# A change to a kernel

A Trainium2 kernel in raw Bass. Each change is traced through the code before it is run; then its result is given, and at the end why.

## The inputs

From the reference program:

~~~python
kernel_name = 'mk_macaron_d1_jaxref_r8_92c561'
_drawn_inputs = setup_inputs
def setup_inputs(seed: int=0):
    np.random.seed(seed)
    _w = jnp.asarray
    def _L0_attn_setup():
        import jax, jax.numpy as jnp
        import numpy as np
        B, L, D_INNER, N_STATE, DT_RANK = (2, 128, 256, 16, 64)
        key = jax.random.key(seed)
        k0, k1, k2, k3 = jax.random.split(key, 4)
        x = jax.random.normal(k0, (B, L, D_INNER), dtype=jnp.float32)
        W_x = jax.random.normal(k1, (DT_RANK + 2 * N_STATE, D_INNER), dtype=jnp.float32) * 0.02
        W_dt = jax.random.uniform(k2, (D_INNER, DT_RANK), minval=-0.1, maxval=0.1, dtype=jnp.float32)
        inv_dt_min = float(np.log(np.expm1(0.001)))
        inv_dt_max = float(np.log(np.expm1(0.1)))
        b_dt = jax.random.uniform(k3, (D_INNER,), minval=inv_dt_min, maxval=inv_dt_max, dtype=jnp.float32)
        A_log = jnp.log(jnp.broadcast_to(jnp.arange(1, N_STATE + 1, dtype=jnp.float32), (D_INNER, N_STATE)))
        D = jnp.ones((D_INNER,), dtype=jnp.float32)
        return {'x': x, 'W_x': W_x, 'W_dt': W_dt, 'b_dt': b_dt, 'A_log': A_log, 'D': D}
    _L0_attn_in = _L0_attn_setup()
    def _L0_ffn_setup():
        import jax, jax.numpy as jnp
        import numpy as np
        SEQ, BS, D, F, E = (128, 2, 256, 256, 8)
        key = jax.random.key(seed)
        ks = jax.random.split(key, 8)
        s = 0.02
        return {'hidden_states': jax.random.normal(ks[0], (SEQ, BS, D), jnp.float32), 'router_w': jax.random.normal(ks[1], (D, E), jnp.float32) * s, 'gate_w': jax.random.normal(ks[2], (E, D, F), jnp.float32) * s, 'up_w': jax.random.normal(ks[3], (E, D, F), jnp.float32) * s, 'down_w': jax.random.normal(ks[4], (E, F, D), jnp.float32) * s, 'shared_gate_w': jax.random.normal(ks[5], (D, F), jnp.float32) * s, 'shared_up_w': jax.random.normal(ks[6], (D, F), jnp.float32) * s, 'shared_down_w': jax.random.normal(ks[7], (F, D), jnp.float32) * s}
    _L0_ffn_in = _L0_ffn_setup()
    _d = {'L0_attn_x': _L0_attn_in['x'], 'L0_attn_W_x': _L0_attn_in['W_x'], 'L0_attn_W_dt': _L0_attn_in['W_dt'], 'L0_attn_b_dt': _L0_attn_in['b_dt'], 'L0_attn_A_log': _L0_attn_in['A_log'], 'L0_attn_D': _L0_attn_in['D'], 'L0_ffn_router_w': _L0_ffn_in['router_w'], 'L0_ffn_gate_w': _L0_ffn_in['gate_w'], 'L0_ffn_up_w': _L0_ffn_in['up_w'], 'L0_ffn_down_w': _L0_ffn_in['down_w'], 'L0_ffn_shared_gate_w': _L0_ffn_in['shared_gate_w'], 'L0_ffn_shared_up_w': _L0_ffn_in['shared_up_w'], 'L0_ffn_shared_down_w': _L0_ffn_in['shared_down_w']}
    _x0 = _d['L0_attn_x']
    _d['L0_attn_x'] = jax.random.normal(jax.random.fold_in(jax.random.key(seed), 1), (4, 512, 256), dtype=_x0.dtype)
    del _x0
    return _d
def setup_inputs(seed=0):
    import zlib
    import numpy as np
    out = dict(_drawn_inputs(seed))
    spreads = {'L0_attn_D': (1.0, 0.2)}
    factors = {'L0_attn_W_x': 4.722,
     'L0_attn_W_dt': 8.0,
     'L0_attn_b_dt': 7.197,
     'L0_attn_A_log': 6.79,
     'L0_ffn_router_w': 8.0,
     'L0_ffn_gate_w': 8.0,
     'L0_ffn_up_w': 8.0,
     'L0_ffn_down_w': 8.0,
     'L0_ffn_shared_gate_w': 4.54,
     'L0_ffn_shared_up_w': 4.483,
     'L0_ffn_shared_down_w': 4.482}
    for name, (base, spread) in spreads.items():
        noise = np.random.default_rng([zlib.crc32(name.encode()), seed]).standard_normal(out[name].shape)
        drawn = base * np.exp(spread * noise) if base else spread * noise
        out[name] = jnp.asarray(drawn.astype(out[name].dtype))
    for name, factor in factors.items():
        out[name] = (out[name] * factor).astype(out[name].dtype)
    return out
~~~

## The kernel

This version passes the check below. Parts that the changes do not touch are left out, as marked.

~~~python
from contextlib import ExitStack
import concourse.bass as bass
from concourse import mybir
ALU = mybir.AluOpType
ACT = mybir.ActivationFunctionType
AX = mybir.AxisListType
F32 = mybir.dt.float32
BF16 = mybir.dt.bfloat16
I32 = mybir.dt.int32
U32 = mybir.dt.uint32
P = 128
LN_EPS = 1e-5
def macaron_kernel(nc, x, w_xT, w_dtT, b_dt, a_log, d_skip, router_w, gate_w, up_w, down_w,
                   sh_gate_w, sh_up_w, sh_down_w, out):
    BATCH, L, D = x.shape
    E, _, F = gate_w.shape
    R = w_dtT.shape[0]
    N = a_log.shape[1]
    KC = D // P
    LT = L // P
    GT = BATCH * LT
    TOK = GT * P
    RUNS = 2
    NR = GT + E - 1
    WIDE = (D + 2, 2 * D + 2)
    XR = 7
    AHEAD = 3
    RING = 4
    TURNS = 3
    STATES = BATCH * N
    BY_DVE = (((2, 2, 2, 1, 1, 2, 2, 2, 0, 0, 0, 1, 0, 1, 0, 1),) + ((1, 1, 2, 1, 1, 2, 2, 2, 0, 0, 0, 1, 0, 1, 0, 1),) * 2
              + ((1, 1, 2, 1, 1, 1, 1, 0, 1, 1, 1, 0, 1, 1, 1, 1),))
    ROUTES = (4, 8, 13)
    DRAINS = (10, 16, 19)
    SHARED = E
    assert D == F == KC * P and L == 512 and GT == 16 and E == 8 and NR == 23 and N == 16
    x_rows = x.rearrange("b l d -> (b l) d").rearrange("(t p) d -> p t d", p=P)
    rows = [nc.dram_tensor(f"rows{r}", [TOK, WIDE[r]], F32, kind="Internal").ap() for r in range(RUNS)]
    row_tiles = [t.rearrange("(t p) w -> p t w", p=P) for t in rows]
    rest = nc.dram_tensor("rest", [TOK, D], F32, kind="Internal").ap()
    rest_tiles = rest.rearrange("(t p) d -> p t d", p=P)
    token_out = nc.dram_tensor("token_out", [TOK, D], F32, kind="Internal").ap()
    c_dram = nc.dram_tensor("c_dram", [BATCH, N, L], F32, kind="Internal").ap()
    out_flat = out.rearrange("b l d -> (b l) d")
    token_out_tiles = token_out.rearrange("(t p) d -> p t d", p=P)
    with ExitStack() as ctx:
        def sb(name, shape, dt=F32):
            return ctx.enter_context(nc.sbuf_tensor(name, shape, dt))
        def sem(name):
            return ctx.enter_context(nc.semaphore(name))
        x_sb = sb("x_sb", [P, GT, D])
        xn_no = sb("xn_no", [P, GT, D + 2])
        xnT = sb("xnT", [P, KC, TOK])
        w_gu = sb("w_gu", [P, KC, E + 1, 2 * F])
        w_dn = sb("w_dn", [P, KC, E + 1, D])
        w_rt = sb("w_rt", [P, KC, E])
# ... lines 57 to 66 left out
        before = sb("before", [P, P], BF16)
# ... lines 68 to 82 left out
        cand = sb("cand", [P, GT, E])
        first = sb("first", [P, GT])
        onehot = sb("onehot", [P, E, GT], BF16)
        score = sb("score", [P, 3, GT])
        upto = sb("upto", [P, E, GT])
        over = sb("over", [P, E, GT])
        n_tiles = sb("n_tiles", [P, E])
        tiles_upto = sb("tiles_upto", [P, E])
        ones_e = sb("ones_e", [P, E])
        start_e = sb("start_e", [P, 2, E])
        slot_m = sb("slot_m", [P, 4, E, GT])
        slot_f = sb("slot_f", [P, GT])
        place = sb("place", [P, 3, GT])
        row_f = sb("row_f", [P, 2, NR])
        row_token = sb("row_token", [P, NR], U32)
        past = slot_m[:, 0:2].rearrange("p c e i -> p (c e i)")[:, 0:NR * E].rearrange("p (j e) -> p j e", e=E)
        expert_f = sb("expert_f", [P, NR])
        expert = sb("expert", [P, NR], I32)
        w_exp = sb("w_exp", [P, KC, L])
        tt = sb("tt", [P, 2, 4, P])
        th = sb("th", [P, 2, F])
        q_sb = sb("q_sb", [P, 2, F])
        h_sb = sb("h_sb", [P, 2, F])
        y_sb = sb("y_sb", [P, 4, D])
        da = sb("da", [P, RING, KC, L])
        hs = sb("hs", [P, RING, KC, L])
        dbx_t = sb("dbx_t", [P, TURNS, LT, D])
        gs = sb("gs", [P, 2, KC, L])
        c_sb = sb("c_sb", [P, RING, L])
        xn = xn_no[:, :, 0:D]
        sh_th = hs[:, 0]
        sh_q = hs[:, 1]
        sh_h = gs
        xr = da[:].rearrange("p u k t -> p (u k t)")[:, 0:XR * WIDE[1]].rearrange("p (u w) -> p u w", u=XR)
        of_place = dbx_t[:, 0].rearrange("p i d -> p (i d)").bitcast(BF16).rearrange("p (i q) -> p i q", i=GT)
        here = dbx_t[:, 2].rearrange("p i d -> p (i d)")[:, 0:GT * NR].rearrange("p (i j) -> p i j", i=GT)
# ... lines 119 to 125 left out
        pair = [ctx.enter_context(nc.psum_tensor(f"bank{2 * i}", [P, 2, 512], F32)) for i in range(4)]
        bank = [pair[i // 2][:, i % 2, :] for i in range(8)]
        H = bank[0:2]
        T, Y = bank[2], bank[3]
        YA = bank[6:8]
        YS = bank[4:6]
        DBX = (pair[0], pair[2])
        YR = (Y, YS[0])
        SEQ = [b[:, 0:2 * NR].rearrange("p (c j) -> p c j", c=2) for b in (YA[0], T)]
        B_T = Y[:, 0:BATCH * LT * N].rearrange("p (b i n) -> p b i n", b=BATCH, i=LT)
        LG = [b.rearrange("p (i e) -> p i e", e=E) for b in (YS[0][:, 0:GT * E], Y[:, 256:256 + GT * E])]
        RANKS = (YS[1][:, 0:E * GT], Y[:, 0:E * GT])
        COUNTS = (YS[1][:, E * GT:2 * E * GT], Y[:, E * GT:2 * E * GT])
        x_in = [sem(f"x_in{b}") for b in range(BATCH)]
        small_in = sem("small_in")
        a_log_in = sem("a_log_in")
        router_in = sem("router_in")
        shared_in = sem("shared_in")
        experts_in = sem("experts_in")
        consts = sem("consts")
        pool_chain = sem("pool_chain")
        dve_chain = sem("dve_chain")
        ln_stats, ln_rstd, ln_xn, ln_tp, ln_xnT = (sem(f"ln_{s}") for s in ("stats", "rstd", "xn", "tp", "xnT"))
        rt_logits, rt_top, rt_exp, rt_onehot, rt_count, rt_read, rt_expert, rt_score, rt_place, rt_seq, rt_ids = (
            sem(f"rt_{s}") for s in ("logits", "top", "exp", "onehot", "count", "read", "expert", "score", "place", "seq",
                                     "ids"))
        sh_gu, sh_tanh, sh_mul, sh_hidden, sh_y, sh_x = (
            sem(f"sh_{s}") for s in ("gu", "tanh", "mul", "hidden", "y", "x"))
        ff_gu, ff_tanh, ff_mul, ff_hidden, ff_tp, ff_tpc, ff_y, ff_yc = (
            sem(f"ff_{s}") for s in ("gu", "tanh", "mul", "hidden", "tp", "tpc", "y", "yc"))
        ff_in = [sem(f"ff_in{u}") for u in range(XR)]
        rest_in = [sem(f"rest_in{u}") for u in range(XR)]
        ff_out = [sem(f"ff_out{u}") for u in range(4)]
        xn_out = sem("xn_out")
        rest_out = sem("rest_out")
        rows_full = sem("rows_full")
        xr_set = sem("xr_set")
        da_zero = sem("da_zero")
        back_in = [sem(f"back_in{b}") for b in range(BATCH)]
        back_x = sem("back_x")
        a_ready = sem("a_ready")
        pj_all, pj_copy, pj_bt, pj_btc, pj_z, pj_abs, pj_max, pj_exp, pj_w, pj_rest, pj_ln, pj_sum, pj_dt, pj_tp, pj_dtx = (
            sem(f"pj_{s}") for s in ("all", "copy", "bt", "btc", "z", "abs", "max", "exp", "w", "rest", "ln", "sum", "dt", "tp",
                                     "dtx"))
        c_rows = sem("c_rows")
        c_in = [sem(f"c_in{u}") for u in range(RING)]
        sc_da, sc_act, sc_dve, sc_dbx, sc_h, sc_g, sc_tp, sc_x = (
            sem(f"sc_{s}") for s in ("da", "act", "dve", "dbx", "h", "g", "tp", "x"))
        sc_last = sem("sc_last")
        def pj_bank(b, k):
            return YA[k] if b == 0 else T
        def turn_bank(c, q):
            return ((T, Y), (T, H[0] if q < 2 else T), (T, T))[c][q % 2]
        def shared_banks(r, b, fo):
            return (H[0], H[1]) if fo == 0 else (YS[0], YS[1]) if r == 1 or b == 3 else (T, Y)
        def hidden_rows(r, b):
            return sg_h if (r, b) == (0, 3) else sh_h[:, b % 2]
        def shared_out(r, q):
            return YA[q % 2] if r == 1 or q // 2 == 3 else YS[q % 2]
        def states_by(engine, s):
            return sum(engine in (("dve",) if v else ()) + (("act",) if v < LT else ()) for v in sum(BY_DVE, ())[0:s])
        def last_one(s):
            return s == STATES - 1
        def seq(b):
            return slice((b % 2) * L, (b % 2 + 1) * L)
        block = ctx.enter_context(nc.Block())
        def uses(u):
            return len(range(u, NR, 4))
        def xr_uses(u):
            return len(range(u, NR, XR))
        @block.sync
        def _(sp):
            def rows_of(b):
                return slice(b * LT, (b + 1) * LT)
            for b in range(BATCH):
                sp.dma_start(x_sb[:, rows_of(b), :], x_rows[:, rows_of(b), :]).then_inc(x_in[b], 16)
                if b == 0:
                    sp.dma_start(w_rt[:], router_w.rearrange("(k p) e -> p k e", p=P)).then_inc(router_in, 16)
            sp.dma_start(w_gu[:, :, SHARED, 0:F], sh_gate_w.rearrange("(k p) f -> p k f", p=P)).then_inc(shared_in, 16)
            sp.dma_start(w_gu[:, :, SHARED, F:], sh_up_w.rearrange("(k p) f -> p k f", p=P)).then_inc(shared_in, 16)
            sp.dma_start(w_dn[:, :, SHARED, :], sh_down_w.rearrange("(k p) f -> p k f", p=P)).then_inc(shared_in, 16)
            for k in range(KC):
                for w, lo in ((gate_w, 0), (up_w, F)):
                    sp.dma_start(w_gu[:, k, 0:E, lo:lo + F],
                                 w[:, k * P:(k + 1) * P, :].rearrange("e p f -> p e f")).then_inc(experts_in, 16)
                sp.dma_start(w_dn[:, k, 0:E, :],
                             down_w[:, k * P:(k + 1) * P, :].rearrange("e p f -> p e f")).then_inc(experts_in, 16)
            sp.dma_start(w_x[:], w_xT.rearrange("(k p) r -> p k r", p=P)).then_inc(small_in, 16)
            sp.dma_start(w_dt[:], w_dtT).then_inc(small_in, 16)
            sp.dma_start(b_sb[:], b_dt).then_inc(small_in, 16)
            sp.dma_start(d_sb[:], d_skip).then_inc(small_in, 16)
            sp.dma_start(a_in[:], a_log.rearrange("(k p) n -> p k n", p=P)).then_inc(a_log_in, 16)
            def xn_rows(r):
                sp.wait_ge(rt_score, r + 1)
                for b in range(BATCH):
                    sp.dma_start(row_tiles[0][:, rows_of(b), :], xn_no[:, rows_of(b), :]).then_inc(xn_out, 16)
                for b in range(BATCH if r == 1 else 0):
                    sp.dma_start(row_tiles[1][:, rows_of(b), 0:D + 2], xn_no[:, rows_of(b), :]).then_inc(rows_full, 16)
            def rest_rows(b):
                sp.wait_ge(sh_x, GT // 2 + LT // 2 * (b + 1))
                sp.dma_start(rest_tiles[:, rows_of(b), :], x_sb[:, rows_of(b), :]).then_inc(rest_out, 16)
                sp.dma_start(row_tiles[1][:, rows_of(b), D + 2:], x_sb[:, rows_of(b), :]).then_inc(rows_full, 16)
            def rows_out(b):
                sp.wait_ge(pj_copy, b + 1)
                sp.dma_start(c_dram[b], proj[R + N:]).then_inc(c_rows, 16)
            def c_load(s):
                if s % N == 0:
                    sp.wait_ge(c_rows, 16 * (s // N + 1))
                if s >= RING:
                    sp.wait_ge(sc_g, s - RING + 1)
                sp.dma_start(c_sb[:, s % RING, :], c_dram[s // N, s % N:s % N + 1, :].to_broadcast([P, L])).then_inc(c_in[s % RING], 16)
            xn_rows(0)
            for u in range(4):
                sp.wait_ge(ff_out[u], 16 * uses(u))
            for b in range(BATCH):
                sp.dma_start(xn[:, rows_of(b), :], token_out_tiles[:, rows_of(b), :]).then_inc(back_in[b], 16)
            rows_out(0)
            for s in range(STATES):
                c_load(s)
                if s % N == 2 and s + N < STATES:
                    rows_out(s // N + 1)
            xn_rows(1)
            for b in range(BATCH):
                rest_rows(b)
            for u in range(4):
                sp.wait_ge(ff_out[u], 16 * uses(u) * RUNS)
        @block.gpsimd
        def _(pool):
            chain = [0]
            def link(ins):
                chain[0] += 1
                ins.then_inc(pool_chain, 1)
                pool.wait_ge(pool_chain, chain[0])
            nc.gpsimd.memset(ident[:], 0.0)
            nc.gpsimd.memset(neg_half[:], -0.5)
            nc.gpsimd.memset(before[:], 1.0)
            nc.gpsimd.memset(ones[:], 1.0)
# ... lines 263 to 268 left out
            nc.gpsimd.iota(col_no[:], [[1, P]], base=0, channel_multiplier=0, allow_small_or_imprecise_dtypes=True)
            link(nc.gpsimd.iota(part_no[:], [[0, 1]], base=0, channel_multiplier=1, allow_small_or_imprecise_dtypes=True))
            nc.gpsimd.affine_select(out=ident[:], in_=ident[:], compare_op=ALU.not_equal, fill=1.0, base=0,
                                    pattern=[[-1, P]], channel_multiplier=1)
            nc.gpsimd.affine_select(out=before[:], in_=before[:], compare_op=ALU.is_gt, fill=0.0, base=0,
                                    pattern=[[1, P]], channel_multiplier=-1)
            nc.gpsimd.memset(keep[:, :, 0:1], 0.0).then_inc(consts, 1)
            def rstd_of(c, b):
                tiles = slice(b * LT, (b + 1) * LT)
                pool.wait_ge(ln_stats, BATCH * c + b + 1)
                link(nc.gpsimd.tensor_scalar(var_eps[:, tiles], mv[:, tiles, 1], 1.0, LN_EPS, ALU.mult, ALU.add))
                nc.gpsimd.tensor_tensor(rstd[:, tiles], var_eps[:, tiles], neg_half[:], ALU.pow).then_inc(ln_rstd, 1)
            def normalise(c, b):
                pool.wait_ge(ln_rstd, BATCH * c + b + 1)
                for i in range(LT * b, LT * (b + 1)):
                    nc.gpsimd.tensor_scalar(xn[:, i], x_sb[:, i, :], mv[:, i, 0:1], rstd[:, i:i + 1],
                                            ALU.subtract, ALU.mult).then_inc(ln_xn, 1)
            def experts(r):
                rows_back = (token_out, out_flat)[r]
                def gather(j, lo, hi, source, done):
                    u = j % XR
                    nc.gpsimd.indirect_dma_start(
                        out=xr[:, u, lo:hi], out_offset=None, in_=source,
                        in_offset=bass.IndirectOffsetOnAxis(ap=row_token[:, j:j + 1], axis=0),
                        bounds_check=TOK - 1, oob_is_err=False).then_inc(done[u], 16)
                pool.wait_ge(rt_ids, r + 1)
                pool.wait_ge(xn_out, 16 * BATCH * (r + 1))
                if r == 0:
                    pool.wait_ge(xr_set, 1)
                else:
                    pool.wait_ge(sc_h, STATES)
                for j in range(XR):
                    gather(j, 0, WIDE[0], rows[0], ff_in)
                if r == 1:
                    pool.wait_ge(rest_out, 16 * BATCH)
                    for j in range(XR):
                        gather(j, WIDE[0], WIDE[1], rest, rest_in)
                    pool.wait_ge(rows_full, 16 * 2 * BATCH)
                for j in range(NR):
                    pool.wait_ge(ff_yc, NR * r + j + 1)
                    nc.gpsimd.indirect_dma_start(
                        out=rows_back, out_offset=bass.IndirectOffsetOnAxis(ap=row_token[:, j:j + 1], axis=0),
                        in_=y_sb[:, j % 4, :], in_offset=None, bounds_check=TOK - 1, oob_is_err=False).then_inc(ff_out[j % 4], 16)
                    if j + XR < NR:
                        gather(j + XR, 0, WIDE[r], rows[r], ff_in)
                    if r == 1 and j in DRAINS:
                        nc.gpsimd.drain()
                if r == 0:
                    nc.gpsimd.drain()
            def combine(b):
                pool.wait_ge(sh_x, LT // 2 * (b + 1))
                pool.wait_ge(back_in[b], 16)
                tiles = slice(LT * b, LT * (b + 1))
                nc.gpsimd.tensor_tensor(x_sb[:, tiles], xn[:, tiles], x_sb[:, tiles], ALU.add).then_inc(back_x, 1)
            def scan(b):
                for n in range(N):
                    s = N * b + n
                    if last_one(s):
                        continue
                    pool.wait_ge(sc_h, s + 1)
                    pool.wait_ge(c_in[s % RING], 16 * (s // RING + 1))
                    if s >= 2:
                        pool.wait_ge(sc_tp, s - 1)
                    nc.gpsimd.tensor_tensor(gs[:, s % 2], hs[:, s % RING], c_sb[:, s % RING].unsqueeze(1).to_broadcast([P, KC, L]),
                                            ALU.mult).then_inc(sc_g, 1)
                    if b == 0 and n == 4:
                        combine(BATCH - 1)
# ... lines 336 to 342 left out
            for b in range(BATCH):
                rstd_of(0, b)
            nc.gpsimd.memset(xr, 0.0).then_inc(xr_set, 1)
            experts(0)
            nc.gpsimd.memset(da[:, :, :, 0:1], 0.0).then_inc(da_zero, 1)
            pool.wait_ge(small_in, 16 * 4)
            pool.wait_ge(consts, 1)
            for k in range(KC):
                nc.gpsimd.tensor_scalar(d_diag[:, k, :], ident[:], d_sb[:, k:k + 1], None, ALU.mult).then_inc(consts, 1)
            for b in range(BATCH - 1):
                rstd_of(1, b)
# ... lines 354 to 359 left out
        def _(act):
            def ln_copy(c, q):
                act.wait_ge(ln_tp, (GT // 2) * c + q + 1)
                src = turn_bank(c, q).rearrange("p (i k t) -> p i k t", i=2, k=KC)
                dst = xnT[:, :, 2 * q * P:(2 * q + 2) * P].rearrange("p k (i t) -> p i k t", i=2)
                nc.scalar.activation(dst, src, ACT.Copy).then_inc(ln_xnT, 1)
            def ln_copies(c, b):
                for q in range(2 * b, 2 * b + 2):
                    ln_copy(c, q)
            def shared_tanh(r, b, fo):
                u = 2 * BATCH * r + 2 * b + fo
                act.wait_ge(sh_gu, u + 1)
                if u >= 2:
                    act.wait_ge(sh_mul, u - 1)
                nc.scalar.activation(sh_th[:, u % 2], shared_banks(r, b, fo)[0], ACT.Tanh, scale=0.5).then_inc(sh_tanh, 1)
            def routed(r):
                def tanh(j):
                    act.wait_ge(ff_gu, NR * r + j + 1)
                    if r > 0 or j >= 2:
                        act.wait_ge(ff_mul, NR * r + j - 1)
                    nc.scalar.activation(th[:, j % 2], H[j % 2][:, 0:F], ACT.Tanh, scale=xr[:, j % XR, D:D + 1]).then_inc(ff_tanh, 1)
                def copy(j, lo=0, hi=4):
                    act.wait_ge(ff_tp, (NR + 2) * r + j + 2)
                    nc.scalar.activation(tt[:, (j + 1) % 2, lo:hi], T[:, lo * P:hi * P].rearrange("p (a t) -> p a t", t=P),
                                         ACT.Copy).then_inc(ff_tpc, 1)
                copy(-1, lo=2)
                for j in range(NR):
                    tanh(j)
                    copy(j, lo=2 if j == 0 else 0, hi=2 if j == NR - 1 else 4)
                copy(NR, hi=2)
            def route(r):
                act.wait_ge(rt_top, r + 1)
                nc.scalar.activation(score[:, 0], top[:], ACT.Exp, scale=-1.0).then_inc(rt_exp, 1)
            def project_copy(b):
                act.wait_ge(pj_all, b + 1)
                if b > 0:
                    act.wait_ge(c_rows, 16 * b)
                    act.wait_ge(pj_bt, b)
                nc.scalar.activation(proj, pj_bank(b, 0)[0:R + 2 * N, :], ACT.Copy).then_inc(pj_copy, 1)
            def project_abs(b, k):
                act.wait_ge(pj_z, KC * b + k + 1)
                if b > 0:
                    act.wait_ge(pj_rest, KC * b)
                nc.scalar.activation(w_exp[:, k], pj_bank(b, k), ACT.Abs, bias=b_sb[:, k:k + 1]).then_inc(pj_abs, 1)
                nc.scalar.activation(dt_sb[:, k, seq(b)], pj_bank(b, k), ACT.Relu, bias=b_sb[:, k:k + 1]).then_inc(pj_max, 1)
            def project_exp(b):
                act.wait_ge(pj_abs, KC * (b + 1))
                nc.scalar.activation(w_exp[:], w_exp[:], ACT.Exp, scale=-1.0).then_inc(pj_exp, 1)
            def project_ln(b):
                act.wait_ge(pj_exp, b + 1)
                if b > 0:
                    act.wait_ge(pj_sum, KC * b)
                nc.scalar.activation(log_w, w_exp[:], ACT.Ln, bias=1.0).then_inc(pj_ln, 1)
            def decay(s):
                if s >= RING:
                    act.wait_ge(sc_h, s - RING + 1)
                for k in range(KC):
                    nc.scalar.activation(da[:, s % RING, k, 1:L], dt_sb[:, k, seq(s // N)][:, 1:L], ACT.Exp,
                                         scale=a_neg[:, k, s % N:s % N + 1]).then_inc(sc_da, 1)
            def outer(s):
                b, n = divmod(s, N)
                mine = LT - BY_DVE[b][n]
                if mine == 0:
                    return
                if s >= TURNS:
                    act.wait_ge(sc_dbx, s - TURNS + 1)
                act.wait_ge(pj_btc, b + 1)
                act.wait_ge(pj_dtx, 2 * b + (mine + 1) // 2)
                for i in range(mine):
                    step = nc.scalar.activation(dbx_t[:, s % TURNS, i, :], dtx_t[:, b % 2, i, :], ACT.Copy, scale=b_t[:, b, i, n:n + 1])
                step.then_inc(sc_act, 1)
            def ahead(s):
                if s % N == 0:
                    act.wait_ge(pj_dt, KC * (s // N + 1))
                decay(s)
                outer(s)
# ... lines 436 to 499 left out
        def _(pe):
# ... lines 501 to 520 left out
            def ln_batch(c, b):
                for q in range(2 * b, 2 * b + 2):
                    ln_transposes(c, q)
            def route(r, b):
                c = 2 * r
                if r == 1:
                    pe.wait_ge(sc_dve, states_by("dve", min(N * (BATCH - 1) + (ROUTES + (N,))[b] + 3, STATES)))
                pe.wait_ge(ln_xnT, (GT // 2) * c + 2 * b + 2)
                for i in range(LT * b, LT * (b + 1)):
                    for k in range(KC):
                        last = nc.tensor.matmul(LG[r][:, i, :], xnT[:, k, i * P:(i + 1) * P], w_rt[:, k, :],
                                                start=(k == 0), stop=(k == KC - 1))
                last.then_inc(rt_logits, 1)
            def count(r):
                pe.wait_ge(rt_onehot, r + 1)
                flat = onehot[:].rearrange("p e i -> p (e i)")
                nc.tensor.matmul(RANKS[r], before[:], flat, start=True, stop=True)
                nc.tensor.matmul(COUNTS[r], ones[:], flat, start=True, stop=True).then_inc(rt_count, 1)
            def sequence(r):
                for i in range(GT):
                    if i % (GT // 2) == 0:
                        pe.wait_ge(rt_place, 2 * r + 1 + i // (GT // 2))
                    last = nc.tensor.matmul(SEQ[r].rearrange("p c j -> p (c j)"), of_place[:, i, :], ids[:, i].rearrange("p c j -> p (c j)"),
                                            start=(i == 0), stop=(i == GT - 1))
                last.then_inc(rt_seq, 1)
            def shared_down(r, b, halves=(0, 1)):
# ... lines 547 to 549 left out
                if (r, b) == (0, 2):
                    pe.wait_ge(ff_yc, NR)
                if (r, b) == (0, 3):
                    pe.wait_ge(pj_dtx, 2)
# ... lines 554 to 564 left out
            def shared_gate_up(r, b, fo):
# ... lines 566 to 571 left out
                if (r, b) == (0, 2):
                    pe.wait_ge(ff_yc, NR)
                if (r, b) == (0, 3):
                    pe.wait_ge(ln_xnT, GT // 2 + 2)
# ... lines 576 to 582 left out
            def routed(r):
                def gate_up(j):
                    e = pe.value_load(expert[0:1, j:j + 1], min_val=0, max_val=E - 1)
                    pe.wait_ge(ff_tpc, (NR + 2) * r + j + 1)
                    if j >= 2:
                        pe.wait_ge(ff_hidden, NR * r + j - 1)
                    for k in range(KC):
                        last = nc.tensor.matmul(H[j % 2][:, :], tt[:, j % 2, 2 + k], w_gu[:, k, bass.ds(e, 1), :].squeeze(1),
                                                start=(k == 0), stop=(k == KC - 1))
                    last.then_inc(ff_gu, 1)
                def turn(j):
# ... lines 594 to 599 left out
                    if j + 1 < NR:
                        u = (j + 1) % XR
                        pe.wait_ge(ff_in[u], 16 * (xr_uses(u) * r + (j + 1) // XR + 1))
                        for k in range(KC):
                            last = nc.tensor.transpose(T[:, (2 + k) * P:(3 + k) * P], xr[:, u, k * P:(k + 1) * P], ident[:])
                    last.then_inc(ff_tp, 1)
                def down(j):
                    e = pe.value_load(expert[0:1, j:j + 1], min_val=0, max_val=E - 1)
                    pe.wait_ge(ff_tpc, (NR + 2) * r + j + 3)
                    if j >= 2:
                        pe.wait_ge(ff_yc, NR * r + j - 1)
                    elif j == 1:
                        pe.wait_ge(sh_x, (4, GT)[r])
                    for k in range(KC):
                        last = nc.tensor.matmul(YR[j % 2][:, 0:D], tt[:, j % 2, k], w_dn[:, k, bass.ds(e, 1), :].squeeze(1),
                                                start=(k == 0), stop=(k == KC - 1))
                    last.then_inc(ff_y, 1)
# ... lines 617 to 629 left out
            def project(b):
                lo = b * L
                pe.wait_ge(ln_xnT, GT // 2 + 2 * b + 2)
                if b > 0:
                    pe.wait_ge(ln_xnT, (GT // 2 + 6, GT // 2 + 6, GT + 2)[b - 1])
                    pe.wait_ge(pj_dtx, 2 * b)
                for k in range(KC):
                    mm = nc.tensor.matmul(pj_bank(b, 0)[0:R + 2 * N, :], w_x[:, k, :], xnT[:, k, lo:lo + L], start=(k == 0), stop=(k == KC - 1))
                mm.then_inc(pj_all, 1)
            def project_bt(b):
                pe.wait_ge(pj_copy, b + 1)
                if b == 0:
                    pe.wait_ge(sh_hidden, 6)
                else:
                    pe.wait_ge(sc_dve, states_by("dve", N * (b - 1) + 4 + 3))
                for i in range(LT):
                    mm = nc.tensor.transpose(B_T[:, b, i, :], proj[R:R + N, i * P:(i + 1) * P], ident[R:R + N, R:R + N])
                mm.then_inc(pj_bt, 1)
            def project_z(b, k):
                pe.wait_ge(pj_copy, b + 1)
                if b > 0 and k > 0:
                    pe.wait_ge(pj_max, KC * b + k)
                if (b, k) == (2, 0):
                    pe.wait_ge(ln_xnT, GT)
                nc.tensor.matmul(pj_bank(b, k), w_dt[:, k * P:(k + 1) * P], proj[0:R], start=True, stop=True).then_inc(pj_z, 1)
            def turn_dt(b, h):
                pe.wait_ge(pj_dt, KC * (b + 1))
                if b > 0 and h > 0:
                    pe.wait_ge(pj_dtx, 2 * b + h)
                dst = YA[h] if b == 0 else T
                for i in range(2):
                    for k in range(KC):
                        lo = (b % 2) * L + (2 * h + i) * P
                        mm = nc.tensor.transpose(dst[:, (i * KC + k) * P:(i * KC + k + 1) * P], dt_sb[:, k, lo:lo + P], ident[:])
                mm.then_inc(pj_tp, 1)
            def turn_dbx(s):
# ... lines 666 to 676 left out
                mm.then_inc(sc_dbx, 1)
            def add(s):
                if s == 0:
                    pe.wait_ge(sh_x, GT // 2)
# ... lines 681 to 692 left out
            def skip(b):
                lo = b * L
                if b == 0:
                    pe.wait_ge(consts, 1 + KC)
                for k in range(KC):
                    for i in range(LT):
                        nc.tensor.matmul(YA[k][:, i * P:(i + 1) * P], xnT[:, k, lo + i * P:lo + (i + 1) * P], d_diag[:, k, :],
                                         start=False, stop=False, skip_group_check=True)
# ... lines 701 to 793 left out
        def _(dve):
            chain = [0]
            def link(ins):
                chain[0] += 1
                ins.then_inc(dve_chain, 1)
                dve.wait_ge(dve_chain, chain[0])
            def stats_of(c, b):
                for i in range(LT * b, LT * (b + 1)):
                    last = nc.vector.bn_stats(stats[:, i], x_sb[:, i, :])
                link(last)
                for i in range(LT * b, LT * (b + 1)):
                    last = nc.vector.bn_aggr(mv[:, i], stats[:, i])
                last.then_inc(ln_stats, 1)
            def normalise(c, b):
                dve.wait_ge(ln_stats, BATCH * c + b + 1)
                dve.wait_ge(ln_rstd, BATCH * c + b + 1)
                for i in range(LT * b, LT * (b + 1)):
                    nc.vector.tensor_scalar(xn[:, i], x_sb[:, i, :], mv[:, i, 0:1], rstd[:, i:i + 1],
                                            ALU.subtract, ALU.mult).then_inc(ln_xn, 1)
            def shared_hidden(r, b, fo):
                u = 2 * BATCH * r + 2 * b + fo
                dve.wait_ge(sh_tanh, u + 1)
                gate, up = shared_banks(r, b, fo)
                nc.vector.scalar_tensor_tensor(out=sh_q[:, fo], in0=sh_th[:, fo], scalar=1.0, in1=gate,
                                               op0=ALU.add, op1=ALU.mult).then_inc(sh_mul, 1)
                dve.wait_ge(sh_mul, u + 1)
                nc.vector.tensor_tensor(hidden_rows(r, b)[:, fo], sh_q[:, fo], up, ALU.mult).then_inc(sh_hidden, 1)
            def route(r):
                dve.wait_ge(rt_logits, BATCH * (r + 1))
                nc.vector.tensor_reduce(top[:], LG[r], AX.X, ALU.max).then_inc(rt_top, 1)
                dve.wait_ge(rt_top, r + 1)
                link(nc.vector.tensor_tensor(is_top[:], LG[r], top[:].unsqueeze(2).to_broadcast([P, GT, E]), ALU.is_equal))
                e_row = e_less[:].unsqueeze(1).to_broadcast([P, GT, E])
                link(nc.vector.tensor_tensor(cand[:], is_top[:], e_row, ALU.mult))
                link(nc.vector.tensor_reduce(first[:], cand[:], AX.X, ALU.min))
                nc.vector.tensor_tensor(onehot[:], e_less[:].unsqueeze(2).to_broadcast([P, E, GT]),
                                        first[:].unsqueeze(1).to_broadcast([P, E, GT]), ALU.is_equal).then_inc(rt_onehot, 1)
                if r == 0:
                    shared_hidden(0, 0, 0)
                else:
                    shared_result(1, 0)
                dve.wait_ge(rt_exp, r + 1)
                link(nc.vector.tensor_scalar(score[:, 1], score[:, 0], 1.0, None, ALU.add))
                link(nc.vector.reciprocal(score[:, 2], score[:, 1]))
                nc.vector.tensor_scalar(xn_no[:, :, D], score[:, 2], 0.5, None, ALU.mult)
                nc.vector.scalar_tensor_tensor(out=xn_no[:, :, D + 1], in0=score[:, 2], scalar=0.25, in1=score[:, 2],
                                               op0=ALU.mult, op1=ALU.mult).then_inc(rt_score, 1)
                if r == 1:
                    shared_hidden(1, 1, 1)
                dve.wait_ge(rt_count, r + 1)
                RANK, COUNT = (t[r].rearrange("p (e i) -> p e i", e=E) for t in (RANKS, COUNTS))
                flat = "p e i -> p (e i)"
                link(nc.vector.tensor_tensor_scan(upto[:].rearrange(flat), keep[:].rearrange(flat),
                                                  COUNT.rearrange(flat), 0.0, ALU.mult, ALU.add))
                nc.vector.tensor_tensor(slot_m[:, 0], upto[:], COUNT, ALU.subtract)
                link(nc.vector.tensor_tensor(over[:], upto[:, :, GT - 1:GT].to_broadcast([P, E, GT]),
                                             tile_first[:].unsqueeze(1).to_broadcast([P, E, GT]), ALU.is_gt))
                nc.vector.tensor_tensor(slot_m[:, 1], slot_m[:, 0], RANK, ALU.add).then_inc(rt_read, 1)
                link(nc.vector.tensor_reduce(n_tiles[:], over[:], AX.X, ALU.add))
                link(nc.vector.tensor_tensor_scan(tiles_upto[:], ones_e[:], n_tiles[:], 0.0, ALU.mult, ALU.add))
                link(nc.vector.tensor_tensor(start_e[:, 0], tiles_upto[:], n_tiles[:], ALU.subtract))
                link(nc.vector.tensor_scalar(start_e[:, 1], start_e[:, 0], float(P), None, ALU.mult))
                link(nc.vector.tensor_tensor(slot_m[:, 2], slot_m[:, 1], start_e[:, 1].unsqueeze(2).to_broadcast([P, E, GT]), ALU.add))
                link(nc.vector.tensor_tensor(slot_m[:, 3], slot_m[:, 2], onehot[:], ALU.mult))
                link(nc.vector.tensor_reduce(slot_f[:], slot_m[:, 3].rearrange("p e i -> p i e"), AX.X, ALU.add))
                shared_hidden(*((0, 0, 1), (1, 2, 0))[r])
                link(nc.vector.tensor_scalar(place[:, 0], slot_f[:], 1.0 / P, -(P / 2 - 0.5) / P, ALU.mult, ALU.add))
                link(nc.vector.tensor_scalar(place[:, 1], place[:, 0], 1.5 * 2.0 ** 23, -1.5 * 2.0 ** 23, ALU.add, ALU.add))
                link(nc.vector.scalar_tensor_tensor(out=place[:, 2], in0=place[:, 1], scalar=-float(P), in1=slot_f[:],
                                                    op0=ALU.mult, op1=ALU.add))
                link(nc.vector.tensor_tensor(here, tile_no[:].unsqueeze(1).to_broadcast([P, GT, NR]),
                                             place[:, 1].unsqueeze(2).to_broadcast([P, GT, NR]), ALU.is_equal))
                nc.vector.tensor_tensor(ids[:, :, 0], here, tile_one[:].unsqueeze(2).to_broadcast([P, GT, NR]), ALU.mult)
                nc.vector.tensor_scalar(ids[:, :, 1], here, part_no[:, 0:1], None, ALU.mult)
                for half in range(2):
                    some = slice(half * GT // 2, (half + 1) * GT // 2)
                    nc.vector.tensor_tensor(of_place[:, some], col_no[:].unsqueeze(1).to_broadcast([P, GT // 2, P]),
                                            place[:, 2, some].unsqueeze(2).to_broadcast([P, GT // 2, P]),
                                            ALU.is_equal).then_inc(rt_place, 1)
                link(nc.vector.tensor_tensor(past, tiles_upto[:].unsqueeze(1).to_broadcast([P, NR, E]),
                                             tile_no[:].unsqueeze(2).to_broadcast([P, NR, E]), ALU.is_le))
                link(nc.vector.tensor_reduce(expert_f[:], past, AX.X, ALU.add))
                nc.vector.tensor_scalar(expert[:], expert_f[:], float(E - 1), None, ALU.min).then_inc(rt_expert, 1)
            def row_ids(r):
                dve.wait_ge(rt_seq, r + 1)
                link(nc.vector.tensor_scalar(row_f[:, 0], SEQ[r][:, 0], float(P), -float(P), ALU.mult, ALU.add))
                link(nc.vector.tensor_tensor(row_f[:, 1], row_f[:, 0], SEQ[r][:, 1], ALU.add))
                link(nc.vector.tensor_scalar(row_f[:, 0], row_f[:, 1], 0.0, float(2 * TOK), ALU.is_lt, ALU.mult))
                nc.vector.tensor_tensor(row_token[:], row_f[:, 1], row_f[:, 0], ALU.add).then_inc(rt_ids, 1)
            def shared_result(r, b, halves=(0, 1)):
                for q in (2 * b + h for h in halves):
                    dve.wait_ge(sh_y, (GT // 2) * r + q + 1)
                    rows = x_sb[:, 2 * q:2 * q + 2]
                    nc.vector.scalar_tensor_tensor(out=rows, in0=shared_out(r, q).rearrange("p (i d) -> p i d", i=2), scalar=0.25,
                                                   in1=rows, op0=ALU.mult, op1=ALU.add).then_inc(sh_x, 1)
            def routed(r):
                def hidden(j):
                    u = j % 2
                    dve.wait_ge(ff_tanh, NR * r + j + 1)
                    nc.vector.scalar_tensor_tensor(out=q_sb[:, u], in0=th[:, u], scalar=1.0, in1=H[u][:, 0:F],
                                                   op0=ALU.add, op1=ALU.mult).then_inc(ff_mul, 1)
                    dve.wait_ge(ff_mul, NR * r + j + 1)
                    if j >= 2:
                        dve.wait_ge(ff_tp, (NR + 2) * r + j + 1)
                    nc.vector.tensor_tensor(h_sb[:, u], q_sb[:, u], H[u][:, F:], ALU.mult).then_inc(ff_hidden, 1)
                def result(j):
                    u = j % 4
                    dve.wait_ge(ff_y, NR * r + j + 1)
                    if r > 0 or j >= 4:
                        dve.wait_ge(ff_out[u], 16 * (uses(u) * r + j // 4))
                    if r == 1 and j < XR:
                        dve.wait_ge(rest_in[j], 16)
                    if r == 0:
                        nc.vector.tensor_scalar(y_sb[:, u], YR[j % 2][:, 0:D], xr[:, j % XR, D + 1:D + 2], None,
                                                ALU.mult).then_inc(ff_yc, 1)
                    else:
                        nc.vector.scalar_tensor_tensor(out=y_sb[:, u], in0=YR[j % 2][:, 0:D], scalar=xr[:, j % XR, D + 1:D + 2],
                                                       in1=xr[:, j % XR, D + 2:], op0=ALU.mult, op1=ALU.add).then_inc(ff_yc, 1)
                for j in range(NR):
                    hidden(j)
                    if j >= 2:
                        result(j - 2)
                result(NR - 2)
                result(NR - 1)
            def combine(b):
                dve.wait_ge(sh_x, LT // 2 * (b + 1))
                dve.wait_ge(back_in[b], 16)
                tiles = slice(LT * b, LT * (b + 1))
                nc.vector.tensor_tensor(x_sb[:, tiles], xn[:, tiles], x_sb[:, tiles], ALU.add).then_inc(back_x, 1)
            def project_bt(b):
                dve.wait_ge(pj_bt, b + 1)
                nc.vector.tensor_copy(b_t[:, b], B_T[:, b]).then_inc(pj_btc, 1)
            def project_w(b, k):
                if k == 0:
                    dve.wait_ge(pj_exp, b + 1)
                    dve.wait_ge(pj_max, KC * (b + 1))
                elif b > 0:
                    dve.wait_ge(pj_dt, KC * b + 1)
                nc.vector.tensor_scalar(pj_bank(b, k), w_exp[:, k], 1.0, -1.0, ALU.add, ALU.add).then_inc(pj_w, 1)
                dve.wait_ge(pj_w, KC * b + k + 1)
                nc.vector.tensor_tensor(pj_bank(b, k), w_exp[:, k], pj_bank(b, k), ALU.subtract).then_inc(pj_rest, 1)
            def project_dt(b, k):
                dve.wait_ge(pj_ln, b + 1)
                dve.wait_ge(pj_rest, KC * b + k + 1)
                nc.vector.tensor_tensor(pj_bank(b, k), log_w[:, k], pj_bank(b, k), ALU.add).then_inc(pj_sum, 1)
                dve.wait_ge(pj_sum, KC * b + k + 1)
                nc.vector.tensor_tensor(dt_sb[:, k, seq(b)], pj_bank(b, k), dt_sb[:, k, seq(b)], ALU.add).then_inc(pj_dt, 1)
            def project_dtx(b, h):
                dve.wait_ge(pj_tp, 2 * b + h + 1)
                src = (YA[h] if b == 0 else T).rearrange("p (i d) -> p i d", i=2)
                nc.vector.tensor_tensor(dtx_t[:, b % 2, 2 * h:2 * h + 2, :], src, xn[:, LT * b + 2 * h:LT * b + 2 * h + 2, :],
                                        ALU.mult).then_inc(pj_dtx, 1)
            def outer(s):
                b, n = divmod(s, N)
# ... lines 948 to 956 left out
                nc.vector.tensor_tensor(dbx_t[:, s % TURNS, LT - mine:, :], dtx_t[:, b % 2, LT - mine:, :],
                                        B_T[:, b, LT - mine:, n:n + 1].to_broadcast([P, mine, D]), ALU.mult).then_inc(sc_dve, 1)
            def scan(b):
                more = b + 1 < BATCH
                for n in range(N):
# ... lines 962 to 971 left out
                    nc.vector.tensor_tensor_scan(hs[:, s % RING].rearrange(flat), da[:, s % RING].rearrange(flat),
                                                 DBX[s % 2][:, :, :].rearrange(flat), 0.0, ALU.mult, ALU.add).then_inc(sc_h, 1)
                    if b == 0 and n in (1, 2):
                        shared_result(0, 3, (n - 1,))
# ... lines 976 to 993 left out
            def last_product():
                dve.wait_ge(sc_h, STATES)
                dve.wait_ge(c_in[(STATES - 1) % RING], 16 * ((STATES - 1) // RING + 1))
                dve.wait_ge(sc_dbx, STATES)
                for k in range(KC):
                    nc.vector.tensor_tensor(last[:, k], hs[:, (STATES - 1) % RING, k], c_sb[:, (STATES - 1) % RING],
                                            ALU.mult).then_inc(sc_last, 1)
            def add_y(b):
                dve.wait_ge(sc_tp, N * (b + 1))
                for k in range(KC):
                    rows = x_sb[:, b * LT:(b + 1) * LT, k * P:(k + 1) * P]
                    nc.vector.tensor_tensor(rows, rows, YA[k].rearrange("p (i d) -> p i d", i=LT), ALU.add).then_inc(sc_x, 1)
            for b in range(BATCH):
                dve.wait_ge(x_in[b], 16)
# ... lines 1008 to 1064 left out
_NAMES = ['x', 'W_x', 'W_dt', 'b_dt', 'A_log', 'D', 'router_w', 'gate_w', 'up_w', 'down_w',
          'shared_gate_w', 'shared_up_w', 'shared_down_w']
def kernel(**inputs):
# ... lines 1068 to 1072 left out
    for name in _NAMES:
# ... lines 1074 to 1081 left out
        args.append(nc.dram_tensor("in_" + name, a.shape, mybir.dt.from_np(a.dtype), kind="ExternalInput").ap())
    shape = np.asarray(inputs["L0_attn_x"]).shape
    out = nc.dram_tensor("out", shape, F32, kind="ExternalOutput").ap()
# ... lines 1085 to 1088 left out
~~~

## The check

Each version is built for the chip and then run in the instruction-level simulator with its race detector on. The run must end, and the outputs must be finite and agree with the reference within bounds. A version can fail by a data race, a semaphore race, a deadlock, NaN or inf, wrong values, a read of memory that it has not written, or a refusal by the build. The simulator fills memory that was never written with NaN and refuses most reads of bytes that still belong to an earlier tile.

## Change 1, to the kernel above

~~~diff
--- before.py
+++ after.py
@@ -22,7 +22,7 @@
     TOK = GT * P
     RUNS = 2
     NR = GT + E - 1
-    WIDE = (D + 2, 2 * D + 2)
+    WIDE = (D + 2, 2 * D + 4)
     XR = 7
     AHEAD = 3
     RING = 4
@@ -37,8 +37,7 @@
     x_rows = x.rearrange("b l d -> (b l) d").rearrange("(t p) d -> p t d", p=P)
     rows = [nc.dram_tensor(f"rows{r}", [TOK, WIDE[r]], F32, kind="Internal").ap() for r in range(RUNS)]
     row_tiles = [t.rearrange("(t p) w -> p t w", p=P) for t in rows]
-    rest = nc.dram_tensor("rest", [TOK, D], F32, kind="Internal").ap()
-    rest_tiles = rest.rearrange("(t p) d -> p t d", p=P)
+    half_rows = rows[1].rearrange("t (h w) -> (t h) w", h=2)
     token_out = nc.dram_tensor("token_out", [TOK, D], F32, kind="Internal").ap()
     c_dram = nc.dram_tensor("c_dram", [BATCH, N, L], F32, kind="Internal").ap()
     out_flat = out.rearrange("b l d -> (b l) d")
@@ -95,6 +94,7 @@
         place = sb("place", [P, 3, GT])
         row_f = sb("row_f", [P, 2, NR])
         row_token = sb("row_token", [P, NR], U32)
+        row_half = sb("row_half", [P, 2, XR], U32)
         past = slot_m[:, 0:2].rearrange("p c e i -> p (c e i)")[:, 0:NR * E].rearrange("p (j e) -> p j e", e=E)
         expert_f = sb("expert_f", [P, NR])
         expert = sb("expert", [P, NR], I32)
@@ -158,7 +158,7 @@
         ff_out = [sem(f"ff_out{u}") for u in range(4)]
         xn_out = sem("xn_out")
         rest_out = sem("rest_out")
-        rows_full = sem("rows_full")
+        table_set = sem("table_set")
         xr_set = sem("xr_set")
         da_zero = sem("da_zero")
         back_in = [sem(f"back_in{b}") for b in range(BATCH)]
@@ -218,13 +218,10 @@
             def xn_rows(r):
                 sp.wait_ge(rt_score, r + 1)
                 for b in range(BATCH):
-                    sp.dma_start(row_tiles[0][:, rows_of(b), :], xn_no[:, rows_of(b), :]).then_inc(xn_out, 16)
-                for b in range(BATCH if r == 1 else 0):
-                    sp.dma_start(row_tiles[1][:, rows_of(b), 0:D + 2], xn_no[:, rows_of(b), :]).then_inc(rows_full, 16)
+                    sp.dma_start(row_tiles[r][:, rows_of(b), 0:D + 2], xn_no[:, rows_of(b), :]).then_inc(xn_out, 16)
             def rest_rows(b):
                 sp.wait_ge(sh_x, GT // 2 + LT // 2 * (b + 1))
-                sp.dma_start(rest_tiles[:, rows_of(b), :], x_sb[:, rows_of(b), :]).then_inc(rest_out, 16)
-                sp.dma_start(row_tiles[1][:, rows_of(b), D + 2:], x_sb[:, rows_of(b), :]).then_inc(rows_full, 16)
+                sp.dma_start(row_tiles[1][:, rows_of(b), D + 2:2 * D + 2], x_sb[:, rows_of(b), :]).then_inc(rest_out, 16)
             def rows_out(b):
                 sp.wait_ge(pj_copy, b + 1)
                 sp.dma_start(c_dram[b], proj[R + N:]).then_inc(c_rows, 16)
@@ -240,10 +237,12 @@
             for b in range(BATCH):
                 sp.dma_start(xn[:, rows_of(b), :], token_out_tiles[:, rows_of(b), :]).then_inc(back_in[b], 16)
             rows_out(0)
+            sp.dma_start(row_tiles[1][:, :, D + 2:], xn_no[:]).then_inc(table_set, 16)
             for s in range(STATES):
                 c_load(s)
                 if s % N == 2 and s + N < STATES:
                     rows_out(s // N + 1)
+            sp.wait_ge(table_set, 16)
             xn_rows(1)
             for b in range(BATCH):
                 rest_rows(b)
@@ -285,12 +284,12 @@
                                             ALU.subtract, ALU.mult).then_inc(ln_xn, 1)
             def experts(r):
                 rows_back = (token_out, out_flat)[r]
-                def gather(j, lo, hi, source, done):
+                def gather(j, lo, hi, source, done, row):
                     u = j % XR
                     nc.gpsimd.indirect_dma_start(
                         out=xr[:, u, lo:hi], out_offset=None, in_=source,
-                        in_offset=bass.IndirectOffsetOnAxis(ap=row_token[:, j:j + 1], axis=0),
-                        bounds_check=TOK - 1, oob_is_err=False).then_inc(done[u], 16)
+                        in_offset=bass.IndirectOffsetOnAxis(ap=row, axis=0),
+                        bounds_check=source.shape[0] - 1, oob_is_err=False).then_inc(done[u], 16)
                 pool.wait_ge(rt_ids, r + 1)
                 pool.wait_ge(xn_out, 16 * BATCH * (r + 1))
                 if r == 0:
@@ -298,19 +297,18 @@
                 else:
                     pool.wait_ge(sc_h, STATES)
                 for j in range(XR):
-                    gather(j, 0, WIDE[0], rows[0], ff_in)
+                    gather(j, 0, WIDE[0], (rows[0], half_rows)[r], ff_in, (row_token[:, j:j + 1], row_half[:, 0, j:j + 1])[r])
                 if r == 1:
                     pool.wait_ge(rest_out, 16 * BATCH)
                     for j in range(XR):
-                        gather(j, WIDE[0], WIDE[1], rest, rest_in)
-                    pool.wait_ge(rows_full, 16 * 2 * BATCH)
+                        gather(j, WIDE[0], WIDE[1], half_rows, rest_in, row_half[:, 1, j:j + 1])
                 for j in range(NR):
                     pool.wait_ge(ff_yc, NR * r + j + 1)
                     nc.gpsimd.indirect_dma_start(
                         out=rows_back, out_offset=bass.IndirectOffsetOnAxis(ap=row_token[:, j:j + 1], axis=0),
                         in_=y_sb[:, j % 4, :], in_offset=None, bounds_check=TOK - 1, oob_is_err=False).then_inc(ff_out[j % 4], 16)
                     if j + XR < NR:
-                        gather(j + XR, 0, WIDE[r], rows[r], ff_in)
+                        gather(j + XR, 0, WIDE[r], rows[r], ff_in, row_token[:, j + XR:j + XR + 1])
                     if r == 1 and j in DRAINS:
                         nc.gpsimd.drain()
                 if r == 0:
@@ -879,7 +877,13 @@
                 link(nc.vector.tensor_scalar(row_f[:, 0], SEQ[r][:, 0], float(P), -float(P), ALU.mult, ALU.add))
                 link(nc.vector.tensor_tensor(row_f[:, 1], row_f[:, 0], SEQ[r][:, 1], ALU.add))
                 link(nc.vector.tensor_scalar(row_f[:, 0], row_f[:, 1], 0.0, float(2 * TOK), ALU.is_lt, ALU.mult))
-                nc.vector.tensor_tensor(row_token[:], row_f[:, 1], row_f[:, 0], ALU.add).then_inc(rt_ids, 1)
+                if r == 0:
+                    nc.vector.tensor_tensor(row_token[:], row_f[:, 1], row_f[:, 0], ALU.add).then_inc(rt_ids, 1)
+                else:
+                    link(nc.vector.tensor_tensor(row_f[:, 1], row_f[:, 1], row_f[:, 0], ALU.add))
+                    for h in range(2):
+                        nc.vector.tensor_scalar(row_half[:, h], row_f[:, 1, 0:XR], 2.0, float(h), ALU.mult, ALU.add)
+                    nc.vector.tensor_copy(row_token[:], row_f[:, 1]).then_inc(rt_ids, 1)
             def shared_result(r, b, halves=(0, 1)):
                 for q in (2 * b + h for h in halves):
                     dve.wait_ge(sh_y, (GT // 2) * r + q + 1)
@@ -908,7 +912,7 @@
                                                 ALU.mult).then_inc(ff_yc, 1)
                     else:
                         nc.vector.scalar_tensor_tensor(out=y_sb[:, u], in0=YR[j % 2][:, 0:D], scalar=xr[:, j % XR, D + 1:D + 2],
-                                                       in1=xr[:, j % XR, D + 2:], op0=ALU.mult, op1=ALU.add).then_inc(ff_yc, 1)
+                                                       in1=xr[:, j % XR, D + 2:2 * D + 2], op0=ALU.mult, op1=ALU.add).then_inc(ff_yc, 1)
                 for j in range(NR):
                     hidden(j)
                     if j >= 2:
~~~

### Trace

1. The diff, hunk by hunk.
   - `WIDE` becomes (258, 516).
   - DRAM tensor `rest` goes. `half_rows` is a view of `rows[1]`, [2048, 516] seen as [4096, 258].
   - `row_half` [P, 2, 7] U32 is new in SBUF.
   - Semaphore `rows_full` goes and `table_set` comes.
   - `xn_rows(r)` writes columns 0:258 of `row_tiles[r]`. `rest_rows` writes columns 258:514 of `row_tiles[1]`.
   - SP gets a new DMA after `rows_out(0)`, reading all of `xn_no` into columns 258:516 of `row_tiles[1]`. SP waits for it before `xn_rows(1)`.
   - `gather` takes its index AP and uses `source.shape[0] - 1` as its bound. In run 1 the first seven tiles gather from `half_rows`.
   - `row_ids(1)` makes `row_half`, and `row_token` by a copy.
   - `result` reads `xr` columns 258:514.

2. Shapes and space. `xr` takes 7*516 = 3612 elements of `da`, which has 4*2*512 = 4096 per partition, so the wider slot fits. `row_half` is 56 bytes per partition, and growth this small needs no sum. Half row 2t is columns 0:258 of token t and half row 2t+1 is columns 258:516. Both gather widths are 258, since WIDE[0] = 258 and 516 - 258 = 258.

3. Indices. For an empty row, `SEQ` gives 0, so `row_f[:, 1]` is -128, and `row_f[:, 0]` is 4096. The sum 3968 exceeds 2047 and is skipped. Doubled it is 7936 or 7937, above the bound 4095, so it is skipped as well. For a real token 2047 the halves are 4094 and 4095, in bounds. The values are far below 2^24, so they are exact in the fp32 arithmetic.

4. Is `row_half` ready when Pool uses it? It is written by two `tensor_scalar` ops that carry no increment, and `tensor_copy(row_token[:], ...)` after them carries `rt_ids`. The preceding `link` covers `row_f[:, 1]`. The Trainium skill's TRN2 PSUM page calls the VectorE queue strict FIFO, so the last of the three ops finishes behind the others. Pool waits `rt_ids >= 2`. This closes.

5. Semaphore counts. `xn_out` gets 4 increments of 16 per run, 64 then 128; Pool waits `16 * BATCH * (r + 1)` = 64, 128. `rest_out` gets 64 in run 1; Pool waits 64. `rest_in[j]` gets 16 for each j < 7, and `result` waits 16. `ff_in` has the same number of gathers per slot as before. `table_set` goes to 16 once and is waited at 16. All are met by exactly the full set.

6. Does losing `rows_full` leave the later gathers unguarded? For j >= 7 in run 1, `rows[1]` is read full width. Columns 0:258 come from the `xn_out` DMAs, waited at 128; columns 258:514 come from `rest_out`, waited at 64. Columns 514:516 come from the `table_set` DMA, which SP awaited before issuing `xn_rows(1)`. So Pool's `xn_out` wait carries that too, and no unwritten DRAM is gathered. The overwrite of 258:514 by `rest_rows` follows the same SP wait.

7. Now the source of the new DMA: `sp.dma_start(row_tiles[1][:, :, D + 2:], xn_no[:])`. Who writes `xn_no` around that time? `xn = xn_no[:, :, 0:D]` is the same memory. Immediately before, SP issued `sp.dma_start(xn[:, rows_of(b), :], token_out_tiles[...]).then_inc(back_in[b], 16)` for b = 0..3, with no SP wait on `back_in`. The one wait between is `rows_out(0)`: `sp.wait_ge(pj_copy, 1)`.

8. Does `pj_copy >= 1` imply that all four `back_in` DMAs landed? `project_copy(0)` waits `pj_all >= 1`; `project(0)` waits `ln_xnT >= 8 + 0 + 2` = 10, that is, turns 0 and 1 of the second norm, batch 0. So it rests on batch 0. For batch 3 the printed consumer is `combine(BATCH - 1)` on Pool, inside `scan(0)` at n = 4, after `sc_h >= 5`, far later than `pj_copy(0)`. Its `pool.wait_ge(back_in[b], 16)` is therefore no help to SP. Nothing printed makes `back_in[3]` precede the new read of `xn_no[:, 12:16, 0:256]`.

9. Could queue order save it? Both are DMAs issued on SP. The Trainium skill's DMA page says a DMA that reads bytes an earlier DMA writes can see stale data even on the same engine and queue, and that nothing orders DMAs across the 16 engines. By that page only the completion semaphore orders them, and SP does not wait for `back_in`. So a write by `back_in[3]` and the read by `table_set` are unordered.

10. The other side: who writes `xn_no` after the DMA starts? `normalise(c, b)` writes `xn[:, i]` on DVE or Pool, waiting `ln_stats` and `ln_rstd` only. The second norm of batch 3 must follow `combine(3)`, which rewrites `x_sb[:, 12:16]`. That puts it after five scans and thus after `pj_copy(0)`. Its exact call is in a left-out line. Neither `normalise` body waits for `table_set`; the only wait on that name in the diff is SP's, after all 64 `c_load`s.

11. Could a later SP DMA's completion carry it? Pool waits `c_in[0]` at its first scan product, and that `c_load` was issued after the `table_set` DMA. The same DMA page states that completion is not FIFO per issuing engine, so `c_in` reaching 16 says nothing of `table_set`. Route 1's writes of `xn_no[:, :, D]` and `D + 1` are in the same position: `route(1)` waits `rt_logits` and `rt_exp`, neither of which depends on `table_set`. That is a write to bytes which the DMA reads, visible in printed lines.

12. Does the stale content matter? Columns 258:514 are overwritten by `rest_rows` and the pad 514:516 is never read by `result`. The values copied are irrelevant, so the race would not show as wrong numbers. The pad's source `xn_no[:, :, D:D + 2]` was written in run 0 and `rt_score` was waited in `xn_rows(0)`, so it is not unwritten memory.

13. Hangs? SP waits `table_set` after its last `c_load`, and the DMA needs nothing further. No cycle arises.

14. Weighing. Indices, counts, widths and guards of the new tables hold. The initialising DMA reads the whole of `xn_no` while `back_in` DMAs may still write it, and while `normalise` in run 1 and `route(1)` rewrite it with no wait on `table_set`. The forecast is a data race on `xn_no`, met first at the batch 1 to 3 rows. The remaining doubt is whether left-out waits or a queue-order assumption of the simulator cover it.

Verdict before the run: it fails with a data race (chance of passing: 14 in 100).

### Result

The version failed with a data race.

~~~text
RaceCondition: Single-core race (core 0)
READ(xn_no) without proper synchronization with prior op WRITE(xn_no) which is DVE instruction #193, but this READ is only synchronized with DVE instructions through #182. The current op is SDMA packets on HWDGE queue of SP (qSPDynamicHW) engines 0,1,2,3,4,5,6,7,8,9,10,11,12,13,14,15 (#28 on engine 0).
Prior Instruction I-6818 : DVE TensorScalarPtr wait:S[ln_rstd]>=6 out=[dt.float32@xn_no_set+1032:[[4128, 128], [1, 256]]] in=[dt.float32@x_sb_set+1024:[[4096, 128], [1, 256]], dt.float32@mv_set+8:[[32, 128], [1, 1]], dt.float32@rstd_set+4:[[16, 128], [1, 1]]] op0=AluOpType.subtract reverse0=False op1=AluOpType.mult reverse1=False apply_transpose=False is_tensor_scalar_addr=False is_scalar_tensor_tensor=False is_tensor_tensor_scan=False negate_second_output=False  update:S[ln_xn]++1
Current Instruction I-86 :  SP DMACopy out=[dt.float32@rows1_set+258:[[516, 128], [66048, 16], [1, 258]]] in=[dt.float32@xn_no_set:[[4128, 128], [258, 16], [1, 258]]] queue=qSPDynamicHW mode=Copy oob_is_err=True cce_op=AluOpType.bypass single_packet=False ant_dge_precooked=True  update:S[table_set]+=16
~~~

## Trying a fix

Step 14 found this: `ln_rstd>=6` is `normalise(1, 1)`, offset 1032 = 4 * 258 is tile 4, written by DVE #193; the `table_set` read is ordered only through #182. Reading before `back_in`, with SP waiting first, also cures step 9's DMA race.

~~~diff
--- before.py
+++ after.py
@@ -233,4 +233,6 @@
                 sp.dma_start(c_sb[:, s % RING, :], c_dram[s // N, s % N:s % N + 1, :].to_broadcast([P, L])).then_inc(c_in[s % RING], 16)
             xn_rows(0)
+            sp.dma_start(row_tiles[1][:, :, D + 2:], xn_no[:]).then_inc(table_set, 16)
+            sp.wait_ge(table_set, 16)
             for u in range(4):
                 sp.wait_ge(ff_out[u], 16 * uses(u))
@@ -238,10 +240,8 @@
                 sp.dma_start(xn[:, rows_of(b), :], token_out_tiles[:, rows_of(b), :]).then_inc(back_in[b], 16)
             rows_out(0)
-            sp.dma_start(row_tiles[1][:, :, D + 2:], xn_no[:]).then_inc(table_set, 16)
             for s in range(STATES):
                 c_load(s)
                 if s % N == 2 and s + N < STATES:
                     rows_out(s // N + 1)
-            sp.wait_ge(table_set, 16)
             xn_rows(1)
             for b in range(BATCH):
~~~

The read now follows `rt_score >= 1`, as the `xn_out` reads do, and completes before SP issues `back_in`; the later norms and `route(1)` follow `back_in`. `table_set` still reaches 16 once, and `rest_rows` still follows its wait. The remaining risk is a hidden fault in the `half_rows` gathers: the first seven start before `rest_out` is complete, and a check that takes the whole source as read would object. Chance of passing: 70 in 100.

The patched version passed the check.

The run confirms that the reported race is gone and that the `half_rows` gathers raise no objection; it does not isolate step 9's pair, and it was not made on a chip. The patch cures the fault, giving up the copy's overlap with the `back_in` loads and the `c_load` loop. That the later norms and `route(1)` follow `back_in` rests partly on left-out calls. The pair named at the head of the try comes from the message, not from step 14, which names its writer only as `normalise` in run 1.

## Why change 1 failed

The message reports a read with no order after an earlier write of its source. The rule has two sides: a read must be ordered after the writes that come before it and before the writes that follow it. Before the change `xn_rows(0)` had both: SP waits `rt_score`, and Pool's `xn_out` wait leads through `ff_out` to `back_in`.

On a chip the order is equally missing, but the copied values are harmless: `rest_rows` overwrites columns 258:514 and `result` never reads 514:516.

The trace in hindsight. Steps 8 and 10 decided it: `pj_copy` reaches only batch 0 of the second norm, and no `normalise` waits for `table_set`. The conclusion's "batch 1 to 3 rows" matches the reported batch, but the norm is the second one, c = 1, where step 14 writes "in run 1".

The first pair put forward, `back_in` against the read in steps 7 to 9, is not the reported one; whether it is also flagged was not run. By the printed lines the patched version lacks it, since the loads are issued after the `table_set` wait.

Step 10 asks only about writes after the DMA starts, and follows batch 3; in the message the write of batch 1 comes first and the read is not ordered after it.

Step 11 says too much in "says nothing of `table_set`". Within one ring a later packet's write comes after an earlier packet's read, so where the two DMAs use the same rings, a full `c_in` does show that the read of `xn_no` is done. The read ran on engines 0 to 15; the engines of that `c_load` are not printed. Writers behind Pool's `c_in` wait, such as the second norm of batch 3, may therefore be ordered after the read.

Step 10 rested partly on calls in left-out lines. The result settles the doubt that unseen waits might cover the reported pair; it says nothing of queue order between SP's own DMAs, since the reported write is a DVE instruction.

To carry over. When an added DMA reads a buffer, list every writer of that source, here per batch, and check for each one that the read is ordered after the write or the write after the read, directly or through other waits.
